# A change to a kernel

A Trainium2 kernel in raw Bass. Each change is traced through the code before it is run; then its result is given, and at the end why.

## The inputs

From the reference program:

~~~python
kernel_name = 'mk_decoder_postln_d2_seqx_r8_8a0f2f'
~~~

The reference program's inputs, by name, type and shape:

~~~text
x: float32 [16, 64, 256]
ctx_2048: float32 [16, 64, 256]
mask_BxS2_ik0: int32 [16, 64]
L0_attn_Wq: float32 [256, 256]
L0_attn_Wk: float32 [64, 256]
L0_attn_Wv: float32 [64, 256]
L0_attn_memory: float32 [64, 64]
L0_attn_memory_norm: float32 [64, 1]
L0_attn_memory_weight: float32 [1]
L0_xattn_Wq: float32 [64, 64]
L0_xattn_bq: float32 [64]
L0_xattn_Wk: float32 [64, 64]
L0_xattn_bk: float32 [64]
L0_xattn_Wv: float32 [64, 64]
L0_xattn_bv: float32 [64]
L0_xattn_Wo: float32 [64, 64]
L0_xattn_bo: float32 [64]
L0_ffn_rw1: float32 [256, 128]
L0_ffn_rw2: float32 [128, 8]
L0_ffn_w1: float32 [8, 256, 1024]
L0_ffn_b1: float32 [8, 1024]
L0_ffn_w2: float32 [8, 1024, 256]
L0_ffn_b2: float32 [8, 256]
L1_attn_Wq: float32 [256, 256]
L1_attn_Wk: float32 [256, 256]
L1_attn_Wv: float32 [256, 256]
L1_attn_Wo: float32 [256, 256]
L1_attn_Wb: float32 [256, 16]
L1_xattn_Wq: float32 [256, 256]
L1_xattn_bq: float32 [256]
L1_xattn_Wk: float32 [256, 256]
L1_xattn_bk: float32 [256]
L1_xattn_Wv: float32 [256, 256]
L1_xattn_bv: float32 [256]
L1_xattn_Wo: float32 [256, 256]
L1_xattn_bo: float32 [256]
L1_xattn_ln_gamma: float32 [256]
L1_xattn_ln_beta: float32 [256]
L1_xattn_residual_scale: float32 []
L1_ffn_gate_weight: float32 [64, 256]
L1_ffn_inv_mapping: int32 [8, 8]
L1_ffn_mask_up_W: float32 [8, 256, 8]
L1_ffn_gate_W: float32 [8, 176, 256]
L1_ffn_gate_qa: float32 [8, 8, 8, 256]
L1_ffn_gate_qb: float32 [8, 8, 176, 8]
L1_ffn_gate_scale: float32 [8, 176]
L1_ffn_up_W: float32 [8, 176, 256]
L1_ffn_up_qa: float32 [8, 8, 8, 256]
L1_ffn_up_qb: float32 [8, 8, 176, 8]
L1_ffn_up_scale: float32 [8, 176]
L1_ffn_down_W: float32 [8, 256, 176]
L1_ffn_down_qa: float32 [8, 8, 8, 176]
L1_ffn_down_qb: float32 [8, 8, 256, 8]
L1_ffn_down_scale: float32 [8, 256]
L1_ffn_sh_gate_W: float32 [352, 256]
L1_ffn_sh_up_W: float32 [352, 256]
L1_ffn_sh_down_W: float32 [256, 352]
~~~

## The kernel

This version passes the check below. Parts that the changes do not touch are left out, as marked.

~~~python
from contextlib import ExitStack
import numpy as np
import concourse.bass as bass
from concourse import mybir
F32 = mybir.dt.float32
F16 = mybir.dt.float16
BF16 = mybir.dt.bfloat16
I32 = mybir.dt.int32
ALU = mybir.AluOpType
ACT = mybir.ActivationFunctionType
AX = mybir.AxisListType
P = 128
B, S, D = 16, 64, 256
NT = B * S // P
# ... lines 15 to 19 left out
NQ, H0, DH0, DKV = 4, 8, 8, 64
HX, DHX = 8, 8
# ... lines 22 to 25 left out
CH, CHUNKS = 16, 4
E1, FX, KX, RX, I1, TOP1 = 64, 8, 8, 8, 176, 6
TAIL = I1 - P
# ... lines 29 to 31 left out
PACKS = {
    "consts": [("ident", P, (P,)), ("ones", P, (P,)), ("headmask0", P, (H0 // 2,)), ("headmask1", P, (8,)),
# ... lines 34 to 37 left out
               ("before", P, (P,)), ("full_tiles", P, (NT,)), ("tile_no", P, (ROW_TILES,))],
# ... lines 39 to 58 left out
    for name, rows, shape in parts:
# ... lines 60 to 67 left out
    def __init__(self, sem, base=0, before=None):
        self.sem, self.n, self.base, self.before = sem, base, base, before
    def by(self, instruction):
        instruction.then_inc(self.sem, 1)
        self.n += 1
        return self.n
# ... lines 74 to 76 left out
    def take(self, *shape, dtype=F32):
        n = int(np.prod(shape))
        words = n if dtype in (F32, I32, mybir.dt.uint32) else (n + 1) // 2
        words += words % 2
        assert self.at + words <= self.size, (self.at, words)
        v = self.t[:, self.at:self.at + words]
        if dtype != F32:
            v = v.bitcast(dtype)
        v = v[:, 0:n]
        self.at += words
        if len(shape) == 2:
            v = v.rearrange("p (a b) -> p a b", b=shape[1])
        elif len(shape) == 3:
            v = v.rearrange("p (a b c) -> p a b c", b=shape[1], c=shape[2])
        elif len(shape) == 4:
            v = v.rearrange("p (a b c d) -> p a b c d", b=shape[1], c=shape[2], d=shape[3])
        return v
def wide(ap, axis, n):
    v = ap.unsqueeze(axis)
    shape = list(v.shape)
    shape[axis] = n
    return v.to_broadcast(shape)
def build(nc, a):
    ctx = ExitStack()
    with ctx:
        def signal(name):
            return Signal(ctx.enter_context(nc.semaphore(name)))
        renamed = []
        def again(name, old, total):
            renamed.append((name, Signal(old.sem, total, old)))
            return renamed[-1][1]
        ARENA, BEYOND = 48000, 5200
        arena = Arena(ctx.enter_context(nc.sbuf_tensor("arena", [P, ARENA + BEYOND], F32)), ARENA)
        psum = ctx.enter_context(nc.psum_tensor("psum", [P, 8 * BANK], F32))
        def bank(i, n=1):
            return psum[:, i * BANK:(i + n) * BANK]
        x = arena.take(NT, D)
        xt_at = arena.at
        xt = arena.take(KC, B * S)
        con = arena.take(columns(PACKS["consts"]))
        c = views(con, PACKS["consts"])
        ctok = arena.take(NT, D)
        mean_var = arena.take(NT, 2)
        stats = arena.take(NT, 6)
        rstd = arena.take(NT)
        std = arena.take(NT)
        shift = arena.take(NT)
        keep = arena.at
        loaded = {n: signal(f"loaded_{n}") for n in [n for n in PACKS if n != "w_kv1"] + ["x", "x_late", "x_rows", "ctx", "consts_late"]}
        dve_step, act_step, pool_step = signal("dve_step"), signal("act_step"), signal("pool_step")
        xt_ps, xt_sb = signal("xt_ps"), signal("xt_sb")
        x_norm, ln_var, ln_std = signal("x_norm"), signal("ln_var"), signal("ln_std")
        out_done = signal("out_done")
        less_mean = signal("less_mean")
        arena.at = keep
        w_a0 = arena.take(columns(PACKS["w_attn0"]))
        a0 = views(w_a0, PACKS["w_attn0"])
        q0, sig0 = arena.take(2, B * S), arena.take(2, B * S)
        kt0 = arena.take(B * S)
        kb0 = arena.take(B, H0 // 2, S)
        vb0 = arena.take(B, 4, 32)
        AM = 4
        am = arena.take(AM, D)
        sm0 = arena.take(2, 4 * D)
# ... lines 141 to 149 stand in the diff
        assert end0_at <= both_at, (end0_at, both_at)
        arena.at = both_at
        qr = arena.take(2, 2, D)
        onx = arena.take(2, 2, P)
        hi16 = arena.take(2, 2, 2 * D, dtype=F16)
        stack = {"k": arena.take(B, 2, D, dtype=F16)}
        vx = arena.take(B, 2, 4, 64)
        w_x0 = arena.take(columns(PACKS["w_xattn0"]))
        bo_x = arena.take(1)
        q_ps, q_sb, v_ps, v_sb, kb_ready = (signal(n) for n in ("q_ps", "q_sb", "v_ps", "v_sb", "kb_ready"))
# ... lines 160 to 165 stand in the diff
        arena.at = keep
        x0 = views(w_x0, PACKS["w_xattn0"])
        stack["q"] = arena.take(B, 2, D, dtype=F16)
        selm = arena.take(HX, P, dtype=BF16)
        nmx = arena.take(2, 2, HX)
        nmxb = arena.take(2, 2, P, dtype=BF16)
        nmtx = arena.take(2, D, dtype=BF16)
        ptx = arena.take(4, 2, 2, D)
        rsx = arena.take(2, 2, HX)
        otx, ontx = (qr[:, i, :, :] for i in range(2))
        onx = onx[:, :, :, 0:S]
        ident16 = arena.take(P, dtype=BF16)
        EARLY = range(6)
        w_r0 = arena.take(columns(PACKS["w_route0"]))
        r0 = views(w_r0, PACKS["w_route0"])
        lanes0 = r0["less_lanes"].bitcast(F16)
        w2_at = arena.at
        assert w2_at + len(EARLY) * IC0 * D <= both_at, (w2_at, both_at)
        pj_ps, qr_ready, rep_ps, hi_ready, st_ready = (
            signal(n) for n in ("pj_ps", "qr_ready", "rep_ps", "hi_ready", "st_ready"))
        x0_ready = signal("x0_ready")
        vx_ps, vx_sb, selm_ready = signal("vx_ps"), signal("vx_sb"), signal("selm_ready")
        ax_ps, ax_max, nmx_ready, nmtx_ps, nmtx_sb = (
            signal(n) for n in ("ax_ps", "ax_max", "nmx_ready", "nmtx_ps", "nmtx_sb"))
        bx_ps, ptx_ready, pvx_done, onx_ready, otx_ps, otx_sb, ontx_ps, ontx_sb, yx_ps, yx_read = (
            signal(n) for n in ("bx_ps", "ptx_ready", "pvx_done", "onx_ready", "otx_ps", "otx_sb", "ontx_ps", "ontx_sb",
                                "yx_ps", "yx_read"))
        PAIRS, LEAD = HX // 2, 7
        PROJECT0 = [(n, pair) for n in range(2) for pair in (None, 0, 1)]
        arena.at = keep
        r1 = arena.take(B * S)
        prob = arena.take(NT, E0 + 2)
        total0 = arena.take(NT)
        top8 = arena.take(NT, 8)
        both = arena.take(E0, NT + 2)
        tie = arena.take(NT * E0)
        next_tie = arena.take(NT * E0)
        rank = arena.take(NT * E0)
        marks = arena.take(NT, 2 * E0)
        earlier = arena.take(E0, NT + 2)
        active = arena.take(2 * E0)
        gates = arena.take(NT, E0)
        weight_c = arena.take(NT, 2 * E0)
        slot_a = arena.take(NT, E0)
        b1g = arena.take(E0, IC0)
        level0 = arena.take(NT, E0)
        over0 = arena.take(E0, NT)
# ... lines 213 to 234 left out
        arena.at = w2_at
# ... lines 236 to 238 left out
        arena.at = w1_at
# ... lines 240 to 268 left out
        hid_ready = again("hid_ready", ot0_ps, NT)
# ... lines 270 to 274 left out
        arena.at = w_a1_at
        w_a1 = arena.take(columns(PACKS["w_attn1"]))
        a1 = views(w_a1, PACKS["w_attn1"])
        arena.at = keep
# ... lines 279 to 281 left out
        arena.at = first1_at
        nd1, ti1 = arena.take(2, CH, CHUNKS * CH), arena.take(2, CH, CHUNKS * CH)
        arena.at = first1_at
# ... lines 285 to 297 left out
        arena.at = na1_at
# ... lines 299 to 303 left out
        arena.at = end1_at
# ... lines 305 to 325 left out
        pads_blank = again("pads_blank", o0_read, 8)
# ... lines 327 to 345 left out
        arena.at = mid0_at
# ... lines 347 to 350 left out
        arena.at = w2_at - columns(PACKS["w_route0"]) - 2 - B * P
        assert low0_at <= arena.at
        v_kept = arena.take(B, P)
        arena.at = w_a1_at - KC * B * S
# ... lines 355 to 369 left out
        arena.at = keep
        q5 = arena.take(KC, B * S)
        assert arena.at <= ft1_at
        arena.at = ft1_at
# ... lines 374 to 377 left out
        arena.at = xv1_at
# ... lines 379 to 395 left out
        arena.at = w_f1_at
        k5, v5 = arena.take(KC, B * S), arena.take(B, P)
        assert arena.at <= end1_at
        arena.at = w_f1_at
# ... lines 400 to 402 left out
        arena.at = keep
        prob6, mark6 = arena.take(NT, E1), arena.take(NT * E1)
        tie6, rank6 = arena.take(NT * E1), arena.take(NT * E1)
        peak6, more6 = arena.take(NT * FX), arena.take(NT)
        top6 = arena.take(NT, 8)
        map_i, map_f = arena.take(FX * KX, dtype=I32), arena.take(FX * KX)
        wd6 = arena.take(B * S)
        flat6 = arena.take(NT * FX, KX)
        mix6 = arena.take(NT * FX, KX)
        total6 = arena.take(NT * FX)
        mt6 = arena.take(NT, FX * KX + FX)
        wt6 = arena.take(B * S)
        xe6 = arena.take(2, KC, BANK)
        we6 = arena.take(3, B * S)
        scale6 = arena.take(3, B * S)
        wm6 = arena.take(3, B * S)
        aw6 = arena.take(2, BANK)
        g6, h6 = arena.take(4, BANK), arena.take(2, BANK)
        ha6 = arena.take(2, BANK)
        qb6 = arena.take(2, P + TAILS)
        hs6 = arena.take(len(SHARED), BANK)
        w_e3 = arena.take(columns(EXPERT))
        BUFS = 3
        w_ex = [w_e[:, 0, :], w_e[:, 1, :], w_e3]
        ex = [views(w, EXPERT) for w in w_ex]
        assert arena.at <= w_f1_at
        experts_in = [signal(f"experts_in_{i}") for i in range(3)]
        map_in = signal("map_in")
        lg6_ps = again("lg6_ps", pj_ps, 2 * NT)
        wd6_ps = again("wd6_ps", x0_ready, NT)
        flat6_ps = again("flat6_ps", rep_ps, 2 * B)
        wt6_ps = again("wt6_ps", vx_ps, NT + 1)
        sh_ps = again("sh_ps", ax_ps, B * HX)
        sho_ps = again("sho_ps", nmtx_ps, B)
        mid_ps = again("mid_ps", bx_ps, B * PAIRS)
        out6_ps = again("out6_ps", pvx_done, B * 2)
        p6_sub = again("p6_sub", qr_ready, 2 * NT)
        wd6_ready = again("wd6_ready", st_ready, 2 * B)
        sel6_ready = again("sel6_ready", vx_sb, NT + 1)
        m6_sub = again("m6_sub", ax_max, B * HX)
        mix6_ready = again("mix6_ready", nmx_ready, B)
        sh_h = again("sh_h", onx_ready, B)
        mixed_out = signal("mixed_out")
        mix_in = [signal(f"mix_in_{i}") for i in range(3)]
        near_in = [signal("near_in_0")] + [Signal(loaded[n].sem, 16) for n in ("w_attn0", "w_xattn0")]
        scale_in = [Signal(loaded[n].sem, base) for n, base in (("consts", 32), ("consts_late", 32), ("w_route0", 16))]
        scaled6 = signal("scaled6")
# ... lines 450 to 456 stand in the diff
        wt6_sb = again("wt6_sb", ptx_ready, B * PAIRS)
        sh_silu = again("sh_silu", otx_sb, B)
        mid_act = again("mid_act", elu_exp, 1)
        x_act = again("x_act", x_beta, NT)
        less_mean6 = again("less_mean6", kb5_ready, B)
        shift6 = more6
        STEPS = 2 * FX
        ring, by_dve, by_act = {}, {}, {}
        for step in range(-1, STEPS + 1):
            for kind, n in (("g", step), ("u", step), ("x", step + 1), ("t", step), ("a", step + 1), ("d", step - 1)):
                for k in range(KC if kind == "x" else 1):
                    if 0 <= n < STEPS:
                        ring[(kind, k), n] = len(ring)
            for kind, n in (("x", step + 1), ("u", step), ("a", step + 1), ("t", step), ("d", step - 1)):
                for k in range(KC if kind == "x" else 1):
                    if 0 <= n < STEPS:
                        by_dve[(kind, k), n] = len(by_dve)
            for kind in ("g", "silu"):
                if 0 <= step < STEPS:
                    by_act[(kind, 0), step] = len(by_act)
        order = list(ring)
        def bank_free(pe, key):
            if ring[key] >= 4:
                before = order[ring[key] - 4]
                if before in by_dve:
                    pe.wait_ge(mid_dve.sem, mid_dve.base + by_dve[before] + 1)
                else:
                    pe.wait_ge(mid_act.sem, mid_act.base + by_act[before] + 1)
        NORM_PARTS = ["0", "1a", "1b", "2a", "2b", "3a", "3b", "4a", "4b", "5a", "5b", "6a", "6b"]
        norm_no = {name: n for n, name in enumerate(NORM_PARTS)}
        def replicated(u, p):
            return bank(4 + p if u < NT else 4 + 2 * (u % 2) + p)
        def kq_bank(u):
            return 6 + u % 2 if u >= 6 else 2 + u % 2
        block = ctx.enter_context(nc.Block())
        @block.sync
        def _(sp):
            def fetch_expert(e, done):
                sp.dma_start(w2v[:, e, :, :], a["w2"][e]).then_inc(done.sem, 16)
            sp.dma_start(xt[:, :, 0:BANK], a["x_t"][:, :, 0:BANK]).then_inc(loaded["x"].sem, 16)
            sp.dma_start(w_a0, a["w_attn0"]).then_inc(loaded["w_attn0"].sem, 16)
            late = columns(PACKS["consts"][:[n for n, _, _ in PACKS["consts"]].index("selmax")])
            sp.dma_start(w_x0, a["w_xattn0"]).then_inc(loaded["w_xattn0"].sem, 16)
            sp.dma_start(ctok, a["ctx"].rearrange("(j p) d -> p j d", p=P)).then_inc(loaded["ctx"].sem, 16)
            sp.dma_start(con[:, 0:late], a["consts"][:, 0:late]).then_inc(loaded["consts"].sem, 16)
            sp.dma_start(xt[:, :, BANK:], a["x_t"][:, :, BANK:]).then_inc(loaded["x_late"].sem, 16)
            sp.dma_start(con[:, late:], a["consts"][:, late:]).then_inc(loaded["consts_late"].sem, 16)
# ... lines 504 to 509 left out
            sp.dma_start(a["rows"].rearrange("(j p) d -> p j d", p=P), x).then_inc(rows_out.sem, 16)
# ... lines 511 to 579 left out
                    sp.wait_ge(x_norm.sem, 5 * NT)
                    sp.dma_start(map_i[0:E1, :], a["mapping"]).then_inc(map_in.sem, 16)
                    sp.dma_start(w_ex[f], a["experts"][f]).then_inc(experts_in[f].sem, 16)
                    sp.wait_ge(wt6_sb.sem, wt6_sb.base + 2)
                    sp.dma_start(a["mixed"], wt6[0:FX * KX + FX, :]).then_inc(mixed_out.sem, 16)
                    sp.wait_ge(mixed_out.sem, 16)
                    sp.wait_ge(tail_blank.sem, 1)
                    for near in range(BUFS):
                        fetch_mix(near)
                    continue
                if f >= BUFS:
                    sp.wait_ge(out6_ps.sem, out6_ps.base + NT * (f - BUFS + 1))
                sp.dma_start(w_ex[f % BUFS], a["experts"][f]).then_inc(experts_in[f % BUFS].sem, 16)
                if f >= BUFS:
                    fetch_mix(f)
            out_tiles = a["out"].rearrange("(j p) d -> p j d", p=P)
            sp.wait_ge(x_act.sem, x_act.base + 4)
            sp.dma_start(out_tiles[:, 0:4, :], x[:, 0:4, :]).then_inc(out_done.sem, 16)
            sp.wait_ge(x_norm.sem, NT * 5 + 2)
            sp.dma_start(out_tiles[:, 4:6, :], x[:, 4:6, :]).then_inc(out_done.sem, 16)
            sp.wait_ge(x_act.sem, x_act.base + 6)
            sp.dma_start(out_tiles[:, 6:8, :], x[:, 6:8, :]).then_inc(out_done.sem, 16)
            sp.wait_ge(out_done.sem, 48)
        @block.gpsimd
        def _(pool):
            def do(instruction, s=pool_step):
                pool.wait_ge(s.sem, s.by(instruction))
            do(pool.memset(vb0.rearrange("p b q c -> p (b q c)"), 0.0))
            v = vb0.rearrange("p b q c -> p (b q) c")
            do(pool.memset(v[0:64, :, DH0:DH0 + 1], 1.0))
            do(pool.memset(v[64:128, :, CH + DH0:CH + DH0 + 1], 1.0))
            lanes = vx.rearrange("p b s q c -> p (b s q) c")
            for lo, hi in ((DHX, 48), (48 + DHX, 64)):
                do(pool.memset(lanes[:, :, lo:hi], 0.0))
            for lane in range(2):
                do(pool.memset(lanes[:, :, 48 * lane + DHX:48 * lane + DHX + 1], 1.0))
            pool.wait_ge(loaded["consts"].sem, 16)
            for j in range(NT):
                pool.wait_ge(q_sb.sem, 1 + 3 * (j // 4))
                kb_ready.by(pool.tensor_tensor(
                    out=kb0[:, 2 * j:2 * j + 2, :, :],
                    in0=wide(kt0[:, j * P:(j + 1) * P].rearrange("p (b t) -> p b t", b=2), 2, H0 // 2),
                    in1=wide(wide(c["headmask0"], 2, S), 1, 2), op=ALU.mult))
            pool.wait_ge(loaded["x_rows"].sem, 16)
            for j in range(NT):
                pool.wait_ge(mem_read.sem, j + 1)
# ... lines 626 to 633 stand in the diff
            do(pool.tensor_copy(selm, c["selmax"]), selm_ready)
            pool.wait_ge(x_norm.sem, 2 * NT)
            do(pool.memset(b1_cols, 0.0))
            pool.wait_ge(b1_gelu.sem, 1)
            for e in range(E0):
                last = pool.tensor_copy(b1_cols[:, e, :, e], b1g[:, e, :])
            do(last, b1_spread)
            pool.wait_ge(rows_out.sem, 16)
            pool.wait_ge(spots_ready.sem, spots_ready.base + 1)
            for r in range(ROW_TILES + 4):
                if r < ROW_TILES:
                    if r >= 2:
                        pool.wait_ge(xst_ps.sem, xst_ps.base + r - 1)
                    pool.indirect_dma_start(xs[:, r % 2, :], None, a["rows"],
                                            bass.IndirectOffsetOnAxis(ap=spots_i[:, 0, r:r + 1], axis=0))\
                        .then_inc(xs_in[r % 2].sem, 16)
                q = r - 4
                if q >= 0:
                    pool.wait_ge(ys_ready.sem, q + 1)
                    if q == 0:
                        pool.wait_ge(spots_ready.sem, spots_ready.base + 2)
                    pool.indirect_dma_start(a["returned"], bass.IndirectOffsetOnAxis(ap=spots_i[:, 1, q:q + 1], axis=0),
                                            ys[:, q % 2, :], None).then_inc(ys_out[q % 2].sem, 16)
            def keys_by_head(w):
                j, k = divmod(w, 2)
                pool.wait_ge(ft_sb.sem, 2 * j + 1)
                if w >= 3:
                    pool.wait_ge(a1_ps.sem, w - 2)
                for i in range(2):
                    b = 2 * j + i
                    last = pool.tensor_tensor(out=kb1[:, w % 3, i, :, :].rearrange("p h (c i) -> p h c i", i=CH),
                                              in0=wide(kbt1[k][:, b, :, 0:CH], 1, 8),
                                              in1=wide(wide(c["headmask1"], 2, CH), 2, CHUNKS), op=ALU.mult)
                kb1_ready.by(last)
            pool.wait_ge(ys_ready.sem, ROW_TILES)
            do(pool.memset(xv1.rearrange("p u x -> p (u x)"), 0.0), xv1_blank)
            pool.wait_ge(x_norm.sem, 3 * NT)
            pool.wait_ge(k5_out.sem, 16)
            pool.wait_ge(v5_out.sem, 16)
            for keys in kbt1:
                do(pool.memset(keys[:, :, :, CH:32], 0.0), pads_blank)
            pool.tensor_copy(ident1, c["ident"])
            do(pool.tensor_copy(causal1, c["causal"]), causal_ready)
            for w in range(3):
                keys_by_head(w)
            pool.wait_ge(tr1_ps.sem, 2 * NT)
# ... lines 680 to 734 left out
        def _(pe):
# ... lines 736 to 759 left out
            def project_v0(i):
                if i == 0:
                    pe.wait_ge(q_sb.sem, 6)
                for b in range(8 * i, 8 * i + 8):
                    for r in range(2):
                        for k in range(KC):
                            last = pe.matmul(bank(2 + i)[64 * r:64 * r + 64, (b % 8) * 32:(b % 8 + 1) * 32],
                                             xt[:, k, b * S:(b + 1) * S],
                                             a0["wv"][:, k, :].rearrange("p (q r c) -> p q r c", r=2, c=DH0)[:, :, r, :],
                                             start=(k == 0), stop=(k == KC - 1))
                v_ps.by(last)
            def project(u):
# ... lines 772 to 780 left out
                src = ctok if side == "k" else x
                pj_ps.by(pe.matmul(bank(u % 2)[:, 0:D], x0["w" + side], src[:, j, :], start=True, stop=True))
# ... lines 783 to 854 left out
            def turn_out0(j):
                pe.wait_ge(ov0_sb.sem, 2 * j + 2)
                if j >= 1:
                    pe.wait_ge(o0_read.sem, j)
                for g in range(NQ):
                    last = pe.transpose(bank(7)[:, g * P:(g + 1) * P], ov0[:, j % 2, g, :], ident)
                ot0_ps.by(last)
# ... lines 862 to 1133 left out
            def project5(u):
# ... lines 1135 to 1139 left out
                w, src = (kv1["wk"], ct5) if u < 4 else (x1["wq"], xt)
                for k in range(KC):
                    last = pe.matmul(bank(kq_bank(u)), w[:, k, m * P:(m + 1) * P],
                                     src[:, k, n * BANK:(n + 1) * BANK], start=(k == 0), stop=(k == KC - 1))
# ... lines 1144 to 1178 left out
            def turn_heads1(j):
# ... lines 1180 to 1182 left out
                for half, parts in enumerate(((qk1[:, j, 0:D], kw1[:, j % 2, :]), (qk1[:, j, D:2 * D],))):
                    if j >= 1:
                        pe.wait_ge(ft_sb.sem, 2 * (j - 1) + half + 1)
                    for n, src in enumerate(parts):
                        for k in range(KC):
                            last = pe.transpose(bank(6 + half)[:, (2 * n + k) * P:(2 * n + k + 1) * P],
                                                src[:, k * P:(k + 1) * P], ident)
# ... lines 1190 to 1549 left out
        def _(act):
            def do(instruction, s=act_step):
                act.wait_ge(s.sem, s.by(instruction))
            def copy_xt(use, tiles=range(NT)):
                for j in tiles:
                    t = (use - 1) * NT + j
                    act.wait_ge(xt_ps.sem, t + 1)
                    xt_sb.by(act.activation(xt[:, :, j * P:(j + 1) * P],
                                            bank(t % 2)[:, 0:D].rearrange("p (k n) -> p k n", k=KC), ACT.Copy))
            def ln_sqrt(part, lo=0, hi=NT):
                act.wait_ge(ln_var.sem, norm_no[part] + 1)
# ... lines 1561 to 1565 left out
            def keep_project0(u):
# ... lines 1567 to 1569 left out
                q_sb.by(act.activation(kt0[:, at] if pair is None else q0[:, pair, at], bank(2 + u % 2), ACT.Copy))
            def hi_part(u):
                for p in range(2):
                    act.wait_ge(rep_ps.sem, 2 * u + p + 1)
                    if u >= 2:
                        act.wait_ge(st_ready.sem, 2 * (u - 2) + p + 1)
                    hi_ready.by(act.activation(hi16[:, u % 2, p, :], replicated(u, p), ACT.Copy))
            def keep_v0(i):
                if i == 0:
                    act.wait_ge(gate_ready.sem, 1)
                    act.wait_ge(pool_step.sem, 3)
                act.wait_ge(v_ps.sem, i + 1)
                src = bank(2 + i)[:, 0:8 * 32].rearrange("p (b c) -> p b c", c=DH0)
                for r in range(2):
                    rows = slice(64 * r, 64 * r + 64)
                    dst = vb0[rows, 8 * i:8 * i + 8, :, CH * r:CH * r + DH0].rearrange("p b q c -> p (b q) c")
                    v_sb.by(act.activation(dst, src[rows, :, :], ACT.Identity, scale=gate0[rows, 3:4]))
            act.wait_ge(loaded["w_attn0"].sem, 16)
            gate_exp.by(act.activation(gate0[:, 0:1], a0["memw"], ACT.Exp, scale=-1.0))
            act.wait_ge(loaded["w_xattn0"].sem, 16)
            for u in range(2):
                keep_project0(u)
            for u in range(NT + 1):
                if u < 4:
                    keep_project0(u + 2)
                if u >= 1:
                    hi_part(u - 1)
                if 5 <= u < 7:
                    keep_v0(u - 5)
                if u == 7:
                    act.wait_ge(q_sb.sem, 6)
                    elu_exp.by(act.activation(sig0, q0, ACT.Exp))
            act.wait_ge(vx_ps.sem, 1)
            vx_sb.by(act.activation(bo_x, bank(0)[:, 0:1], ACT.Identity, bias=x0["bo"]))
            act.wait_ge(pool_step.sem, 7)
            for n in range(NT):
                j = (n + NT // 2) % NT
                act.wait_ge(vx_ps.sem, n // 4 * 4 + 5)
                dst = vx[:, 2 * j:2 * j + 2, :, :, :].rearrange("p a s q (h c) -> p a (s q) h c", c=16)[:, :, :, 0:4:3, 0:DHX]
                src = bank(4 + 2 * (j // 4), 2).rearrange("p (a x) -> p a x", a=2)[:, :, j % 4 * P:(j % 4 + 1) * P]
                vx_sb.by(act.activation(dst, src.rearrange("p a (x h c) -> p a x h c", h=2, c=DHX), ACT.Copy))
            def keep_probs0(b):
                act.wait_ge(t0_ps.sem, b + 1)
                if b >= 2:
                    act.wait_ge(o0_ps.sem, b - 1)
                pt0_ready.by(act.activation(pt0[:, b % 2, :, :].rearrange("p a b -> p (a b)"), bank(4, 2), ACT.Exp,
                                            scale=float(DH0) ** -0.5))
            def keep_values0(b):
                act.wait_ge(o0_ps.sem, b + 1)
                if b == 0:
                    act.wait_ge(kb_ready.sem, NT)
                if b >= 4:
# ... lines 1622 to 1632 stand in the diff
            for u in range(NT, 2 * NT):
                hi_part(u)
            def copy_max(b):
                act.wait_ge(nmtx_ps.sem, b + 1)
                if b >= 2:
                    act.wait_ge(bx_ps.sem, PAIRS * (b - 1))
                nmtx_sb.by(act.activation(nmtx[:, b % 2, :], bank(6).bitcast(BF16)[:, 2 * D:3 * D], ACT.Copy))
            def copy_out(b):
                act.wait_ge(pvx_done.sem, 2 * (b + 1))
                if b >= 2:
                    act.wait_ge(otx_ps.sem, b - 1)
                otx_sb.by(act.activation(otx[:, b % 2, :], bank(6)[:, 0:D], ACT.Copy))
            def copy_back(b):
                act.wait_ge(ontx_ps.sem, b + 1)
                if b >= 2:
                    act.wait_ge(yx_ps.sem, b - 1)
                ontx_sb.by(act.activation(ontx[0:S, b % 2, :], bank(7)[0:S, D:2 * D], ACT.Copy))
            copy_max(0)
            for b in range(B + 1):
                for p in range(PAIRS):
                    if p == 1 and b >= 1:
                        copy_out(b - 1)
                    if p == 1 and b == B:
                        ln_sqrt("1a", 0, NT - 1)
                    if p == 2 and b + 1 < B:
                        copy_max(b + 1)
                    if p == 3 and b >= 1:
                        copy_back(b - 1)
                    if b < B:
                        n = b * PAIRS + p
                        act.wait_ge(bx_ps.sem, n + 1)
                        if n >= 4:
                            act.wait_ge(pvx_done.sem, (n - 4) // 2 + 1)
                        ptx_ready.by(act.activation(ptx[:, n % 4, :, :, :].rearrange("p a b c -> p (a b c)"),
                                                    bank(2 + 2 * (n % 2), 2), ACT.Exp, scale=float(DHX) ** -0.5))
            copy_xt(1, range(0, 2))
            ln_sqrt("1b", NT - 1, NT)
            copy_xt(1, range(2, NT))
            act.wait_ge(loaded["w_route0"].sem, 16)
            b1_gelu.by(act.activation(b1g, r0["b1"], ACT.Gelu))
            for n in range(2):
                act.wait_ge(r1_ps.sem, n + 1)
                r1_sb.by(act.activation(r1[:, n * BANK:(n + 1) * BANK], bank(2 + n), ACT.Gelu))
            act.wait_ge(p_sub.sem, 1)
            p_exp.by(act.activation(prob, prob, ACT.Exp))
            act.wait_ge(wct_ps.sem, 1)
            for q in range(4):
                rows = slice(32 * q, 32 * q + 2 * E0)
                wct_sb.by(act.activation(wct[rows, 0:2 * P], bank(0)[rows, 0:2 * P], ACT.Copy))
# ... lines 1682 to 1699 left out
            for i in range(4):
                act.wait_ge(v5_ps.sem, i + 1)
                v5_sb.by(act.activation(v_kept[:, 4 * i:4 * i + 4, :].rearrange("p b x -> p (b x)"), bank(4 + i % 2), ACT.Copy))
# ... lines 1703 to 1707 left out
            for j in range(NT):
# ... lines 1709 to 1711 left out
                act.activation(qk1[:, j, :], bank(2 + 2 * (j % 2)), ACT.Copy)
# ... lines 1713 to 1715 left out
                pj1_sb.by(act.activation(vz1[:, j, :], bank(3 + 2 * (j % 2))[:, 0:D + H1], ACT.Copy))
# ... lines 1717 to 1722 left out
            def keep_products(m):
                for r in range(2):
                    act.wait_ge(g1_ps.sem, g1_ps.base + 4 * m + r + 1)
                    na_act.by(act.activation(
                        na1[:, :, 4 * m:4 * m + 4, 32 * r:32 * r + 32],
                        bank((4 * m + r) % 6).rearrange("p (c u x) -> p c u x", c=CHUNKS, u=4), ACT.Copy))
            def gather(g):
                act.wait_ge(na_act.sem, na_act.base + 2 * 4 * (g + 1))
                act.wait_ge(na_dve.sem, na_dve.base + 2 * 4 * (g + 1))
                gather_act.by(act.activation(na1[64:96, 0, g * CH:(g + 1) * CH, :], na1[64:96, 2, g * CH:(g + 1) * CH, :],
                                             ACT.Copy))
            for j in range(NT + 1):
                if j < NT:
                    act.wait_ge(tr1_ps.sem, 2 * j + 1)
                    act.activation(qt1[:, :, j * P:(j + 1) * P], bank(6)[:, 0:D].rearrange("p (k t) -> p k t", k=KC),
                                   ACT.Copy)
                    if j == 0:
                        act.wait_ge(pads_blank.sem, pads_blank.base + 2)
                    for k in range(KC):
                        last = act.activation(
                            kbt1[k][:, 2 * j:2 * j + 2, :, 0:CH].rearrange("p b c i -> p (b c) i"),
                            bank(6)[:, D + k * P:D + (k + 1) * P].rearrange("p (a i) -> p a i", i=CH), ACT.Copy)
# ... lines 1745 to 1756 left out
            for n in range(2 * CHUNKS):
                g, ib = divmod(n, CHUNKS)
                act.wait_ge(nd1_ps.sem, nd1_ps.base + n + 1)
                nd1_sb.by(act.activation(
                    nd1[:, g, :, :].rearrange("p j (c i) -> p i c j", c=CHUNKS)[:, 4 * ib:4 * ib + 4, :, :],
                    bank(n).rearrange("p (i c j) -> p i c j", i=4, c=CHUNKS)[:, :, :, 0:CH], ACT.Copy))
            for chunk in (1, 2):
# ... lines 1764 to 1768 left out
                unit_act.by(act.activation(na1[rows, chunk, :, :].rearrange("p u (h i) -> p (u h) i", i=CH),
                                           wide(c["ident"][rows, 32 * chunk:32 * chunk + CH], 1, B * KC * 8), ACT.Copy))
# ... lines 1771 to 1773 left out
            def keep_probs(w):
# ... lines 1775 to 1778 left out
                pt_sb.by(act.activation(pt1[:, w, :], bank(7), ACT.Copy))
            def keep_solved(t):
                chunk = t // GROUPS
                act.wait_ge(solve_ps.sem, solve_ps.base + t + 1)
                for q in range(3):
                    xv_act.by(act.activation(group_units(t, q)[32 * chunk:32 * chunk + CH],
                                             bank(4 + t % 2)[32 * q:32 * q + CH, 0:D].rearrange("p (m x) -> p m x", m=2),
                                             ACT.Copy))
# ... lines 1787 to 1798 left out
            for j in range(NT):
# ... lines 1800 to 1802 left out
                ot1_sb.by(act.activation(ot1[:, j % 2, :, :], bank(2 + j % 2)[:, 0:D]
                                         .rearrange("p (k t) -> p k t", k=KC), ACT.Copy))
# ... lines 1805 to 1814 left out
            def copy_out5(j):
# ... lines 1816 to 1818 left out
                ot5_sb.by(act.activation(ot5[:, j % 2, :, :], bank(0)[:, 0:D]
                                         .rearrange("p (k t) -> p k t", k=KC), ACT.Copy))
# ... lines 1821 to 1848 left out
            for i in range(2):
                act.wait_ge(wd6_ps.sem, wd6_ps.base + i + 1)
                wd6_sb.by(act.activation(wd6[0:E1, i * BANK:(i + 1) * BANK], bank(6 + i)[0:E1, :], ACT.Copy))
# ... lines 1852 to 1854 left out
            for i in range(2):
                act.wait_ge(wt6_ps.sem, wt6_ps.base + i + 1)
                wt6_sb.by(act.activation(wt6[0:FX * KX + FX, i * BANK:(i + 1) * BANK], bank(6 + i)[0:FX * KX + FX, :],
                                         ACT.Copy))
            shared_silu(1, parts6[1:])
            for n in range(STEPS):
                for i, (kind, src, dst) in enumerate((("g", slice(0, P), slice(0, P)),
# ... lines 1862 to 1867 left out
                    mid_act.by(act.activation(g6[dst, 2 * (n % 2) + i, :], bank(ring[(kind, 0), n] % 4)[src, :],
# ... lines 1869 to 1873 left out
                                            bias=shift6[:, j:j + 1]))
            for j in range(0, NT, 4):
                ln_sqrt("6a" if j == 0 else "6b", j, j + 4)
                normalise_act(range(j, 4) if j == 0 else range(6, NT))
        @block.vector
        def _(dve):
            def do(instruction, s=dve_step):
                dve.wait_ge(s.sem, s.by(instruction))
            def each_tile(*steps):
                before = [0] * NT
                for step in steps:
                    for j in range(NT):
                        if before[j]:
                            dve.wait_ge(dve_step.sem, before[j])
                        before[j] = dve_step.by(step(j))
                dve.wait_ge(dve_step.sem, before[NT - 1])
            def tile_stats(j):
                do(dve.bn_stats(stats[:, j, :], x[:, j, :]))
                do(dve.bn_aggr(mean_var[:, j, :], stats[:, j, :]))
            def add_eps(lo, hi):
                do(dve.tensor_scalar(rstd[:, lo:hi], mean_var[:, lo:hi, 1], EPS, None, ALU.add), ln_var)
            def over_std(part, lo, hi):
                dve.wait_ge(ln_std.sem, norm_no[part] + 1)
                do(dve.reciprocal(rstd[:, lo:hi], std[:, lo:hi]))
            def less_means(lo, hi):
                do(dve.scalar_tensor_tensor(out=shift[:, lo:hi], in0=mean_var[:, lo:hi, 0], scalar=-1.0,
                                            in1=rstd[:, lo:hi], op0=ALU.mult, op1=ALU.mult), less_mean)
            def normalise_tiles(tiles):
                for j in tiles:
                    x_norm.by(dve.tensor_scalar(x[:, j, :], x[:, j, :], mean_var[:, j, 0:1], rstd[:, j:j + 1],
                                                ALU.subtract, ALU.mult))
            def normalise(part, use):
                add_eps(0, NT)
                over_std(part, 0, NT)
                normalise_tiles(range(NT))
                dve.wait_ge(x_norm.sem, (use + 1) * NT)
            dve.wait_ge(gate_exp.sem, 1)
            do(dve.tensor_scalar(gate0[:, 1:2], gate0[:, 0:1], 1.0, None, ALU.add))
            do(dve.reciprocal(gate0[:, 2:3], gate0[:, 1:2]))
            do(dve.tensor_scalar(gate0[:, 3:4], gate0[:, 2:3], -1.0, 1.0, ALU.mult, ALU.add), gate_ready)
            do(dve.tensor_scalar(a0["mem"][:, 0:DKV], a0["mem"][:, 0:DKV], gate0[:, 2:3], None, ALU.mult))
            def softmax0(b):
                dve.wait_ge(s0_ps.sem, b + 1)
                if b >= 2:
                    dve.wait_ge(t0_ps.sem, b - 1)
                scores = bank(2 * (b % 2), 2).rearrange("p (h t) -> p h t", t=S)
                do(dve.tensor_reduce(mx0[:, b % 2, :], scores, AX.X, ALU.max))
# ... lines 1921 to 1933 stand in the diff
                dve.wait_ge(x0_ready.sem, j + 1)
                tile_stats(j)
            def rope_x(u):
                dve.wait_ge(pj_ps.sem, u + 1)
                if u >= 2:
                    dve.wait_ge(rep_ps.sem, 2 * (u - 1))
                do(dve.scalar_tensor_tensor(out=qr[:, u % 2, :, :], in0=wide(bank(u % 2)[:, 0:D], 1, 2),
                                            scalar=x0["bk" if u < NT else "bq"], in1=c["angles"],
                                            op0=ALU.add, op1=ALU.mult), qr_ready)
            def stack_x(u):
                side, j = ("k", u) if u < NT else ("q", u - NT)
                for p in range(2):
                    dve.wait_ge(hi_ready.sem, 2 * u + p + 1)
                    do(dve.scalar_tensor_tensor(
                        out=stack[side][:, 2 * j + p, :, :].rearrange("p a b -> p (a b)"), in0=hi16[:, u % 2, p, :],
                        scalar=c["lo_" + side], in1=replicated(u, p), op0=ALU.mult, op1=ALU.add), st_ready)
            def memory_out0(m):
                dve.wait_ge(mem_ps.sem, 2 * m + 2)
                src = bank(2 + 4 * (m % 2), 2).rearrange("p (e x) -> p e x", e=2)[:, :, 0:260].rearrange("p e (j g c) -> p j g e c", j=2, g=2)
                do(dve.reciprocal(rm0.rearrange("p j (g e) -> p j g e", g=2), src[:, :, :, :, DKV]))
                for i in range(2):
                    j = 2 * m + i
                    if j >= AM:
                        dve.wait_ge(xa_ready.sem, j - AM + 1)
                    mem_read.by(dve.tensor_tensor(
                        out=am[:, j % AM, :].rearrange("p (g e c) -> p g e c", g=2, e=2), in0=src[:, i, :, :, 0:DKV],
                        in1=wide(rm0[:, i, :].rearrange("p (g e) -> p g e", g=2), 3, DKV), op=ALU.mult))
                dve.wait_ge(mem_read.sem, 2 * m + 2)
            dve.wait_ge(loaded["w_xattn0"].sem, 16)
            dve.wait_ge(loaded["consts"].sem, 16)
            for u in range(NT + 1):
                if u < NT:
                    rope_x(u)
                if u >= 1:
                    stack_x(u - 1)
                if u == 7:
                    dve.wait_ge(elu_exp.sem, 1)
                    do(dve.tensor_scalar(sig0, sig0, 1.0, -1.0, ALU.min, ALU.add))
                    do(dve.tensor_tensor(out=sig0, in0=q0, in1=sig0, op=ALU.max), elu_ready)
            for m in range(2):
                memory_out0(m)
            softmax0(0)
            for m in range(2, NT // 2):
                memory_out0(m)
            for b in range(1, B + 4):
                if b < B:
                    softmax0(b)
# ... lines 1981 to 2004 left out
            def divide_x(b):
                dve.wait_ge(otx_ps.sem, b + 1)
                src = bank(7)[:, 0:D].rearrange("p (t h c) -> p t h c", t=2, h=HX)
                do(dve.reciprocal(rsx[:, b % 2, :, :], src[:, :, :, DHX]))
                if b >= 2:
                    dve.wait_ge(ontx_ps.sem, b - 1)
                do(dve.tensor_tensor(out=onx[:, b % 2, :, :].rearrange("p t (h c) -> p t h c", h=HX),
                                     in0=src[:, :, :, 0:DHX], in1=wide(rsx[:, b % 2, :, :], 3, DHX), op=ALU.mult),
# ... lines 2013 to 2110 left out
            do(dve.reciprocal(total0, total0))
# ... lines 2112 to 2175 left out
            for j in range(NT):
# ... lines 2177 to 2181 left out
                src, ta, tb = (v.rearrange("p (h c) -> p h c", c=DH1) for v in (qk1[:, j, :], turn_a, turn_b))
                dve.tensor_tensor(out=ta, in0=src, in1=wide(c["cos1"], 1, 2 * H1), op=ALU.mult)
                dve.tensor_tensor(out=tb[:, :, 0:half], in0=src[:, :, half:DH1],
                                  in1=wide(c["sin1"][:, 0:half], 1, 2 * H1), op=ALU.mult)
                do(dve.tensor_tensor(out=tb[:, :, half:DH1], in0=src[:, :, 0:half],
# ... lines 2187 to 2189 left out
            do(dve.reciprocal(rk1, std1))
            dve.wait_ge(bz_exp.sem, 1)
            do(dve.tensor_scalar(beta1, beta1, 1.0, None, ALU.add))
            do(dve.reciprocal(beta1, beta1))
# ... lines 2194 to 2257 left out
            for i in range(4):
                dve.wait_ge(vb1_ps.sem, i + 1)
                dve.wait_ge(blank1.sem, 3)
                src = bank(6 + i % 2).rearrange("p (q c) -> p q c", c=DH1)
                dst = vb1[:, 4 * i:4 * i + 4, :, :].rearrange("p b q (r c) -> p (b q) r c", r=2)
                dve.tensor_copy(dst[0:64, :, 0, 0:DH1], src[0:64, :, :])
                do(dve.tensor_copy(dst[64:128, :, 1, 0:DH1], src[64:128, :, :]), vb1_sb)
            def divide1(j):
                dve.wait_ge(o1_ps.sem, j + 1)
                src = bank(j % 2)[:, 0:H1 * 17].rearrange("p (h c) -> p h c", c=17)
                do(dve.reciprocal(rs1[:, j % 2, :], src[:, :, DH1]))
                if j >= 2:
                    dve.wait_ge(ot1_ps.sem, j - 1)
                do(dve.tensor_tensor(out=on1[:, j % 2, :].rearrange("p (h c) -> p h c", c=DH1),
                                     in0=src[:, :, 0:DH1], in1=wide(rs1[:, j % 2, :], 2, DH1), op=ALU.mult),
# ... lines 2273 to 2299 left out
            def divide5(j):
                dve.wait_ge(o5_ps.sem, 2 * j + 2)
                src = bank(6 + j % 2)[:, 0:H1 * 17].rearrange("p (h c) -> p h c", c=17)
                r = rs5[:, j % 2, :]
                do(dve.tensor_scalar(r, src[:, :, DH1], 1.0 + 1e-8, None, ALU.mult))
                do(dve.reciprocal(r, r))
                if j >= 2:
                    dve.wait_ge(ot5_ps.sem, j - 1)
                do(dve.tensor_tensor(out=on5[:, j % 2, :].rearrange("p (h c) -> p h c", c=DH1),
                                     in0=src[:, :, 0:DH1], in1=wide(r, 2, DH1), op=ALU.mult), on5_ready)
# ... lines 2310 to 2389 left out
            do(dve.reciprocal(peak6[:, 0:NT], peak6[:, 0:NT]))
# ... lines 2391 to 2406 left out
            do(dve.reciprocal(peak6, peak6))
# ... lines 2408 to 2411 left out
            def take_sum(j):
                dve.wait_ge(out6_ps.sem, out6_ps.base + 4 * (STEPS - 2) + (j | 1) + 1)
                do(dve.tensor_tensor(out=x[:, j, :], in0=bank(4 + j // 2)[:, j % 2 * D:(j % 2 + 1) * D], in1=x[:, j, :],
                                     op=ALU.add), out6_read)
# ... lines 2416 to 2432 left out
            def hidden6(n, i):
                kind, src, rows = (("u", slice(0, P), P), ("t", slice(64, 64 + TAIL), TAIL))[i]
# ... lines 2435 to 2438 left out
                do(dve.tensor_tensor(out=(h6, ha6)[i][0:rows, n % 2, :], in0=g6[src, 2 * (n % 2) + i, :],
                                     in1=bank(ring[(kind, 0), n] % 4)[src, :], op=ALU.mult), mid_dve)
# ... lines 2441 to 2487 left out
def constants():
# ... lines 2489 to 2493 left out
    head = np.concatenate([i(DKV) // DH0, i(H0)])
    k["headmask0"] = (r[:, None] // DH0 % 4 == i(H0 // 2)).astype(n)
# ... lines 2496 to 2525 left out
def packed(parts, arrays):
    out = []
    for name, rows, shape in parts:
        part = np.asarray(arrays[name], dtype=np.float32).reshape(rows, -1)
        out.append(np.concatenate([part, np.zeros((P - rows, part.shape[1]), np.float32)]))
    return np.ascontiguousarray(np.concatenate(out, 1))
def chunks(w, rows=P):
# ... lines 2533 to 2535 left out
def kernel(**inputs):
# ... lines 2537 to 2589 left out
    for f in range(FX):
# ... lines 2591 to 2593 left out
        experts.append(packed(EXPERT, {
# ... lines 2595 to 2600 left out
            "mu": np.concatenate([part for half in (mu[:, :P], mu[:, P:])
                                  for part in (half, np.zeros((64 - KX, P), np.float32))])}))
# ... lines 2603 to 2618 left out
    for name, rows in (("rows", B * S), ("returned", 2 * B * S + ROW_TILES * P)):
# ... lines 2620 to 2625 left out
~~~

## The check

Each version is built for the chip and then run in the instruction-level simulator with its race detector on. The run must end, and the outputs must be finite and agree with the reference within bounds. A version can fail by a data race, a semaphore race, a deadlock, NaN or inf, wrong values, a read of memory that it has not written, or a refusal by the build. The simulator fills memory that was never written with NaN and refuses most reads of bytes that still belong to an earlier tile.

## Change 1, to the kernel above

~~~diff
--- before.py
+++ after.py
@@ -141,9 +141,10 @@
         mx0 = arena.take(2, 2 * H0)
         pt0 = arena.take(2, 4, D)
         ov0 = kt0.rearrange("p (a g n) -> p a g n", a=2, g=NQ)
-        rs0 = arena.take(NQ * H0)
+        rs0 = arena.take(2, NQ * H0)
+        DIVIDED0 = NT - 2
         rm0 = arena.take(2, NQ)
-        t0 = arena.take(2, NQ * H0, DH0)
+        t0 = arena.take(2, NQ * H0, DH0 + 1)
         gate0 = arena.take(4)
         end0_at = arena.at
         both_at = ARENA - columns(PACKS["w_xattn0"]) - 2 - 2 * 2 * D - 2 * 2 * P - 2 * 2 * D - B * 2 * D // 2 - B * 2 * 4 * 64 - 2
@@ -160,6 +161,7 @@
         elu_exp, elu_ready = signal("elu_exp"), signal("elu_ready")
         gate_exp, gate_ready, mem_ps, mem_read = (
             signal(n) for n in ("gate_exp", "gate_ready", "mem_ps", "mem_read"))
+        rs0_ready = again("rs0_ready", gate_ready, 1)
         s0_ps, s0_ready, t0_ps, pt0_ready, o0_ps, ov0_sb, ot0_ps, o0_read, xa_ready = (
             signal(n) for n in ("s0_ps", "s0_ready", "t0_ps", "pt0_ready", "o0_ps", "ov0_sb", "ot0_ps",
                                 "o0_read", "xa_ready"))
@@ -450,7 +452,7 @@
         tail_blank = signal("tail_blank")
         mid_dve = again("mid_dve", v_sb, 4)
         qb6_ready = again("qb6_ready", mem_read, NT)
-        out6_read = again("out6_read", gate_ready, 1)
+        out6_read = again("out6_read", rs0_ready, 1 + DIVIDED0)
         p6_exp = again("p6_exp", less_mean, 2)
         wd6_sb = again("wd6_sb", hi_ready, 2 * B)
         m6_exp = again("m6_exp", nmtx_sb, B)
@@ -626,8 +628,11 @@
                 xa_ready.by(pool.tensor_tensor(out=x[:, j, :], in0=x[:, j, :], in1=am[:, j % AM, :], op=ALU.add))
             for j in range(NT):
                 pool.wait_ge(o0_read.sem, j + 1)
-                x0_ready.by(pool.tensor_tensor(out=x[:, j, :], in0=x[:, j, :],
-                                               in1=t0[:, j % 2, :, :].rearrange("p a b -> p (a b)"), op=ALU.add))
+                part, rows = t0[:, j % 2, :, 0:DH0], x[:, j, :].rearrange("p (h c) -> p h c", c=DH0)
+                if j < DIVIDED0:
+                    pool.wait_ge(rs0_ready.sem, rs0_ready.base + j + 1)
+                    do(pool.tensor_tensor(out=part, in0=part, in1=wide(rs0[:, j % 2, :], 2, DH0), op=ALU.mult))
+                x0_ready.by(pool.tensor_tensor(out=rows, in0=rows, in1=part, op=ALU.add))
             pool.wait_ge(x_norm.sem, NT)
             pool.wait_ge(loaded["consts_late"].sem, 16)
             do(pool.memset(nmxb.rearrange("p a b c -> p (a b c)"), 0.0))
@@ -1622,11 +1627,19 @@
                     act.wait_ge(ot0_ps.sem, b // 2 - 1)
                 ov0_sb.by(act.activation(ov0[:, b // 2 % 2, :, (b % 2) * S:(b % 2 + 1) * S],
                                          bank(6)[:, (b % 2) * D:(b % 2 + 1) * D].rearrange("p (g s) -> p g s", g=NQ), ACT.Copy))
+            def keep_out0(j):
+                act.wait_ge(ot0_ps.sem, j + 1)
+                if j >= 2:
+                    act.wait_ge(x0_ready.sem, j - 1)
+                o0_read.by(act.activation(t0[:, j % 2, :, :], bank(7).rearrange("p (h c) -> p h c", c=CH)[:, :, 0:DH0 + 1],
+                                          ACT.Copy))
             for b in range(B + 1):
                 if b < B:
                     keep_probs0(b)
                 if b >= 1:
                     keep_values0(b - 1)
+                if b >= 4 and b % 2 == 0 and b // 2 - 2 < DIVIDED0:
+                    keep_out0(b // 2 - 2)
             ln_sqrt("0")
             act.wait_ge(less_mean.sem, 1)
             normalise_x(range(NT))
@@ -1921,13 +1934,16 @@
                 do(dve.tensor_tensor(out=sm0[:, b % 2, :].rearrange("p (h t) -> p h t", t=S), in0=scores,
                                      in1=wide(mx0[:, b % 2, :], 2, S), op=ALU.subtract), s0_ready)
             def finish0(j):
-                dve.wait_ge(ot0_ps.sem, j + 1)
-                src = bank(7).rearrange("p (h c) -> p h c", c=CH)
-                do(dve.reciprocal(rs0, src[:, :, DH0]))
-                if j >= 2:
+                if j < DIVIDED0:
+                    dve.wait_ge(o0_read.sem, j + 1)
+                    do(dve.reciprocal(rs0[:, j % 2, :], t0[:, j % 2, :, DH0]), rs0_ready)
+                else:
+                    dve.wait_ge(ot0_ps.sem, j + 1)
+                    src = bank(7).rearrange("p (h c) -> p h c", c=CH)
                     dve.wait_ge(x0_ready.sem, j - 1)
-                do(dve.tensor_tensor(out=t0[:, j % 2, :, :], in0=src[:, :, 0:DH0], in1=wide(rs0, 2, DH0), op=ALU.mult),
-                   o0_read)
+                    do(dve.reciprocal(rs0[:, j % 2, :], src[:, :, DH0]))
+                    do(dve.tensor_tensor(out=t0[:, j % 2, :, 0:DH0], in0=src[:, :, 0:DH0],
+                                         in1=wide(rs0[:, j % 2, :], 2, DH0), op=ALU.mult), o0_read)
                 if j >= 1:
                     added_stats(j - 1)
             def added_stats(j):
~~~

### Trace

1. Hunks in order.
- Allocation: `rs0` goes from 32 to 64 words, `t0` from `(2, 32, 8)` to `(2, 32, 9)`, and `DIVIDED0` = 6. `rm0`, `t0` and `gate0` move up.
- `rs0_ready` reuses the semaphore of `gate_ready` from base 1.
- `out6_read` now follows `rs0_ready`, base 7.
- Pool: for j < 6 a wait on `rs0_ready`, an in-place multiply of `t0` by `rs0`, then the add into `x`.
- ACT: `keep_out0(j)` copies bank 7 into `t0`, increments `o0_read`, and is called at b = 4, 6, ..., 14.
- DVE: `finish0` does only a reciprocal from `t0` for j < 6, and reads bank 7 itself for j = 6, 7.

2. Space. Growth is 32 + 64 = 96 words, 384 bytes per partition, against `assert end0_at <= both_at`. The pack widths are left out, so the total cannot be formed. The growth is small. Sizes 64 and 576 are even, so `take` adds no padding.

3. Shapes. Bank 7 is 512 words, viewed as 32 heads of 16; `[:, :, 0:9]` is [128, 32, 9], equal to `t0[:, j % 2, :, :]`. Column 8 holds the sum, the same column that `src[:, :, DH0]` took before. On Pool, `part` is [128, 32, 8], `rows` splits 256 into 32 x 8, and `wide(rs0[:, j % 2, :], 2, DH0)` is [128, 32, 8]. Pool touches only SBUF, as the Trainium skill's PSUM page demands; ACT reads fp32 PSUM, which that page allows. All operands start at partition 0.

4. Does the semaphore chain count right? `gate_ready` is incremented once, by `gate0[:, 3:4]`. `rs0_ready` starts at n = 1 and DVE takes it to 2..7 for j = 0..5. Pool waits for 1 + j + 1 = 2..7. `out6_read` starts at 7 = 1 + 6. ACT's `wait_ge(gate_ready.sem, 1)` can be met first only by the gate increment, since `do` makes DVE wait after each one. These counts agree.

5. `o0_read` now has two producers. The ACT body is built before the DVE body, so ACT brings n to 6, and DVE's `do(..., o0_read)` waits for 7 and 8. Could DVE's increment come before ACT's sixth? `finish0(6)` waits `ot0_ps` >= 7; `turn_out0(6)` on PE first waits `o0_read` >= 6. So all six ACT increments precede it. The total of 8 matches `again("pads_blank", o0_read, 8)`.

6. Bank 7. PE writes tile j after `o0_read` >= j. Tile 0: ACT reads after `ot0_ps` >= 1 and signals on the copy itself, and PE writes tile 1 after that. Tile 5 is the last for ACT; PE writes tile 6 after `o0_read` 6, DVE reads it twice, and its multiply carries count 7; PE writes tile 7 after 7. No two engines meet in bank 7 here. The other ACT reads in this loop are banks 4, 5 and 6, and softmax reads banks 0 to 3.

7. Slots of `t0`. Tile 0: ACT writes slot 0; DVE reads column 8 after `o0_read` 1; Pool waits `o0_read` 1 and `rs0_ready` 2, multiplies, waits through `pool_step`, then adds. Tile 2: ACT waits `x0_ready` >= 1, so Pool's add of tile 0 is over, and with it DVE's reciprocal, which Pool had waited for. Tile 5: ACT waits `x0_ready` >= 4, tile 3 done. Tile 6: DVE waits `x0_ready` >= 5, tile 4 done, before it writes slot 0. Tile 7 waits 6. Pool's multiply writes columns 0 to 7, DVE reads column 8, and they are ordered besides.

8. Slots of `rs0`. Did dropping `x0_ready` from DVE's j < 6 branch expose the slot? At j = 2 DVE waits `o0_read` >= 3, which ACT gives only after `x0_ready` >= 1, and that add follows Pool's read of `rs0` slot 0. At j = 6 the reciprocal comes after `dve.wait_ge(x0_ready.sem, 5)`. The indirect order holds.

9. Pool's reads of `x`. Tile 0 of `x` was written by an `xa_ready` add on Pool. DVE waited `xa_ready` >= 4 inside `memory_out0` before any `finish0`, and `rs0_ready` carries that to Pool. From tile 1 on, Pool's own `do` on the previous multiply adds a self-wait. The GPSIMD page's warning about other cores' partitions does not bite: every lane reads its own partition.

10. Can ACT stall for ever? At b = 4 it runs `keep_probs0(4)`, `keep_values0(3)`, then `keep_out0(0)`, which needs `ot0_ps` 1. `turn_out0(0)` needs `ov0_sb` 2, given at b = 2. The hazard is PE issuing work that needs `keep_probs0(5)` before `turn_out0(0)`. The PE loop is left out; already `keep_values0(4)` on ACT, at b = 5, needs `ot0_ps` 1, so the turn is due near there. For the following turn, `turn_out0(1)` needs `ov0_sb` 4 and now `o0_read` 1; ACT's next item after `keep_values0(3)` is `keep_out0(0)`, whose own need is earlier on PE. No cycle appears from the printed waits.

11. Can DVE stall? `finish0(j)` now needs ACT at b = 2j + 4, thus `softmax0(2j + 4)`. The calls of `finish0` are in left-out lines. The loop `range(1, B + 4)` ends at 19, which suits a call at b = 2j + 5 (7 gives 19), after `softmax0(2j + 5)`, but that placement is not printed. With it, tile 0 finishes after `softmax0(5)` and ACT needed only 4. Tile 5 comes at 15, ACT at 14. `keep_out0(5)` needs `x0_ready` 4, thus `rs0_ready` for tile 3, at DVE b = 11. `added_stats(j - 1)` needs an add whose reciprocal was given one call earlier. It progresses.

12. `pool_step` gains six increments after its seventh. The printed fixed waits are 3 and 7 on ACT, both met by the memsets before the new ones. Later Pool work that others need, `selm` and `b1_cols`, ends with its own named signal, and the `nmxb` memset precedes `selm_ready`. Any fixed wait above 7 in left-out lines cannot be seen.

13. Later overlays of this region: Pool's last `rs0` read is tile 5, which `finish0(7)` has awaited through `x0_ready` 6, and the last `t0` read is Pool's final add, as before. Consumers that wait for the last add or for `x_norm` cover both. The values equal the old ones: product then add, with the same reciprocal.

14. Weighing. No printed fault was found. The riskiest new access is ACT's write of `t0[:, j % 2]` while Pool or DVE may still use tile j - 2; `act.wait_ge(x0_ready.sem, j - 1)` closes it. What remains open is the unseen placement of `turn_out0` and `finish0` (deadlock), and less so the space sum and absolute `pool_step` waits. The forecast is a pass.

Verdict before the run: it passes the check (chance of passing: 81 in 100).

### Result

The version passed the check. It also gave the right result on a Trainium2 chip.

## Why change 1 passed

A near version failed with a data race:

~~~text
RaceCondition: Single-core race (core 0)
READ(arena) without proper synchronization with prior op WRITE(arena) which is DVE instruction #1043, but this READ is only synchronized with DVE instructions through #1042.
Prior Instruction I-12604 : DVE TensorTensor wait:S[pvx_done]>=90 out=[dt.float32@arena_set:[[53200, 128], [1, 256]]] in=[dt.float32@psum_set+2048:[[4096, 128], [1, 256]], dt.float32@arena_set:[[53200, 128], [1, 256]]] op=AluOpType.add  update:S[gate_ready]++1
Current Instruction I-12606 : DVE BNStats wait:S[gate_ready]>=2 out=[dt.float32@arena_set+9316:[[53200, 128], [1, 6]]] in=[dt.float32@arena_set:[[53200, 128], [1, 256]]]  update:S[dve_step]++1
~~~

From that version to this one:

~~~diff
--- before.py
+++ after.py
@@ -453,5 +453,5 @@
         mid_dve = again("mid_dve", v_sb, 4)
         qb6_ready = again("qb6_ready", mem_read, NT)
-        out6_read = again("out6_read", gate_ready, 1)
+        out6_read = again("out6_read", rs0_ready, 1 + DIVIDED0)
         p6_exp = again("p6_exp", less_mean, 2)
         wd6_sb = again("wd6_sb", hi_ready, 2 * B)
~~~

The easiest place to break is the third name given to one semaphore. `gate_ready` is raised once. `rs0_ready = again("rs0_ready", gate_ready, 1)` then adds one count per tile for `j < DIVIDED0`, that is six, so the semaphore stands at 7 before the last phase. `again` takes the old total as an argument, and `Signal` starts `n` and `base` there. The passing line is `again("out6_read", rs0_ready, 1 + DIVIDED0)`, so the first `take_sum` raises the count to 8 and the wait for it asks for 8.

The near version kept `again("out6_read", gate_ready, 1)`. Its base of 1 makes the first wait ask for 2, which the reciprocals in `finish0` had met long before. The message shows this: I-12604, the `take_sum` add for tile 0 (`pvx_done` >= 90 is 32 + 56 + 2), writes `x` at arena offset 0 and updates `gate_ready`. I-12606, BNStats, reads those bytes after `wait:S[gate_ready]>=2`, so it is ordered only through DVE #1042.

The deciding rule comes from the code (a wait is met by the total of all earlier increments) and from the message. The Trainium skill's VectorE page adds that the pipeline DRAIN does not make a same-engine read after write safe.

The new hand-over of `t0` also holds: `act.wait_ge(x0_ready.sem, j - 1)` guards slot reuse.

The trace in hindsight. The forecast was right. Step 4 decided it: it counted `rs0_ready` from 2 to 7 and matched "`out6_read` starts at 7 = 1 + 6", the exact line on which the near version fails. Step 14 ranked `t0` slot reuse as the riskiest access; that is closed, but the near run shows the base of `out6_read` to be at least as fragile. Steps 10 and 11 rested on unprinted placements of `turn_out0` and `finish0`, and step 11 guessed a call at b = 2j + 5; the pass shows no deadlock but does not confirm that placement. The pass also settles the space assertion of step 2 and the doubt in step 12 about fixed `pool_step` waits. The chip run gave the right result separately.

To carry over. When a change puts a new renamed signal on a semaphore that a later name already reuses, recount the total and check that the later name's base includes every new increment; a base left too low lets its waits pass before the increments that they stand for.
